# A change to a kernel

A Trainium2 kernel in Tile for eight cores. Each change is traced through the code before it is run; then its result is given, and at the end why.

## The inputs

From the reference program:

~~~python
kernel_name = 'mk_perceiver_d1_seqx_r8_101271'
~~~

The reference program's inputs, by name, type and shape, before any split over the cores:

~~~text
x: bfloat16 [2, 128, 256]
ctx_2048: bfloat16 [2, 2048, 256]
L0_xattn_Wq: bfloat16 [256, 256]
L0_xattn_Wk: bfloat16 [256, 256]
L0_xattn_Wv: bfloat16 [256, 256]
L0_attn_W_qkv: bfloat16 [256, 768]
L0_attn_b_qkv: bfloat16 [768]
L0_attn_W_out: bfloat16 [256, 256]
L0_attn_b_out: bfloat16 [256]
L0_ffn_gate_w: bfloat16 [64, 256]
L0_ffn_w_gate_up: bfloat16 [64, 352, 256]
L0_ffn_w_down: bfloat16 [64, 256, 176]
L0_ffn_ws_gate_up: bfloat16 [704, 256]
L0_ffn_ws_down: bfloat16 [256, 352]
~~~

## The kernel

This version passes the check below.

~~~python
import math
import concourse.bass as bass
from concourse import mybir
from concourse.bass import MemoryType
from concourse.masks import make_identity
from contextlib import ExitStack
BF = mybir.dt.bfloat16
F32 = mybir.dt.float32
ACT = mybir.ActivationFunctionType
ALU = mybir.AluOpType
AX = mybir.AxisListType
ET = mybir.EngineType
HG = ("core_b", "hbm")
ALL8 = ("core_a", "core_b", "hbm")
def input_shard_spec():
    return {
        "x": ("core_a", None, None),
        "ctx_2048": ("core_a", None, None),
        "L0_xattn_Wk": (HG, None),
        "L0_xattn_Wv": (HG, None),
        "L0_attn_W_qkv": (None, HG),
        "L0_attn_b_qkv": (HG,),
        "L0_ffn_w_gate_up": (ALL8, None, None),
        "L0_ffn_w_down": (ALL8, None, None),
    }
def bc(ap, axis, n):
    ap = ap.unsqueeze(axis)
    shape = list(ap.shape)
    shape[axis] = n
    return ap.to_broadcast(shape)
def kernel(tc, ins, outs):
    with ExitStack() as es:
        _kernel(tc, ins, outs, es)
def _kernel(tc, ins, outs, es):
    nc = tc.nc
    full = lambda h: h[tuple(slice(None) for _ in h.shape)]
    ins = {n: full(h) for n, h in ins.items()}
    out = full(outs[0])
    x_d, ctx_d = ins["x"], ins["ctx_2048"]
    groups = [list(range(8))]
    cst = es.enter_context(tc.tile_pool(name="cst", bufs=1))
    wrk = es.enter_context(tc.tile_pool(name="wrk", bufs=2))
    es.enter_context(tc.manual_schedule(engines={ET.PE, ET.Activation, ET.DVE, ET.SP, ET.Pool}))
    xs = cst.tile([128, 256], BF, name="xs")
    wkv = cst.tile([128, 2, 128], BF, name="wkv")
    wq = cst.tile([128, 2, 256], BF, name="wq")
    ctxT = cst.tile([128, 2, 2048], BF, name="ctxT")
    starts, chunks = [0, 2, 4, 8, 12], [2, 2, 4, 4, 4]
    def load_ctx(t, n):
        r = slice(t * 128, (t + n) * 128)
        nc.sync.dma_start_transpose(out=ctxT[:, :, r], in_=ctx_d[0, r, :])
    nc.scalar.dma_start(out=wq[:], in_=ins["L0_xattn_Wq"].rearrange("(o p) d -> p o d", p=128))
    nc.scalar.preload_act_table_set("natural_log_exp_and_others")
    nc.sync.dma_start(out=xs[:], in_=x_d[0])
    nc.sync.dma_start(out=wkv[:, 1, :], in_=ins["L0_xattn_Wv"].rearrange("r (h d) -> (r h) d", h=2))
    nc.gpsimd.dma_start(out=wkv[:, 0, :], in_=ins["L0_xattn_Wk"].rearrange("r (h d) -> (r h) d", h=2))
    load_ctx(0, 4)
    load_ctx(4, 4)
    load_ctx(8, 8)
    ps = es.enter_context(tc.tile_pool(name="ps", bufs=1, space=MemoryType.PSUM))
    cnt = [0, 0, 0]
    def bk(b, shape, dt=F32):
        cnt[0] += 1
        return ps.tile(shape, dt, name=f"b{b}_{cnt[0]}", offset=2048 * b, bufs=1)
    def ps_s():
        cnt[1] += 1
        return bk(2 * ((cnt[1] + 1) % 2), [128, 2, 512])
    def ps_tr(shape, dt=BF):
        cnt[2] += 1
        return bk(4 + cnt[2] % 2, shape, dt)
    def ps_pj(shape):
        return bk(6, shape)
    ones = cst.tile([128, 128], BF, name="ones")
    nc.vector.memset(ones[:], 1.0)
    eps5 = cst.tile([128, 1], F32, name="eps5")
    nc.vector.memset(eps5[:], 1e-5)
    eps6 = cst.tile([128, 1], F32, name="eps6")
    nc.vector.memset(eps6[:], 1e-6)
    qh = cst.tile([128, 544], BF, name="qh")
    nc.vector.memset(qh[:], 0.0)
    pid = nc.vector.partition_id()
    grp = pid % 4
    bat = pid // 4
    idf = cst.tile([128, 128], F32, name="idf")
    make_identity(nc, idf[:])
    idb = cst.tile([128, 128], BF, name="idb")
    acc = bk(7, [128, 2, 128])
    def warm(n):
        for _ in range(n):
            nc.tensor.matmul(
                acc[:, 0, :], lhsT=ones[:], rhs=ones[:], start=True, stop=True, skip_group_check=True
            )
    pid_pe = nc.tensor.partition_id()
    bat_pe = pid_pe // 4
    grp_pe = pid_pe % 4
    warm(14)
    wgu_d = ins["L0_ffn_w_gate_up"]
    guT = cst.tile([128, 2, 2, 1408], BF, name="guT")
    wd = cst.tile([128, 2, 8, 176], BF, name="wd")
    wqkv = cst.tile([128, 2, 192], BF, name="wqkv")
    wout = cst.tile([64, 4, 256], BF, name="wout")
    bout = cst.tile([128, 256], BF, name="bout")
    bqkv = cst.tile([128, 192], BF, name="bqkv")
    gw = cst.tile([64, 256], BF, name="gw")
    sguT = cst.tile([128, 2, 704], BF, name="sguT")
    sd = cst.tile([128, 2, 384], BF, name="sd")
    for j in range(2):
        for g in range(2):
            nc.sync.dma_start(
                out=wqkv[64 * g + 32 * j : 64 * g + 32 * j + 32],
                in_=ins["L0_attn_W_qkv"].rearrange("(j k g c) n -> j g c k n", j=2, k=2, g=2)[j, g],
            )
    dr = es.enter_context(tc.tile_pool(name="dr", bufs=1, space=MemoryType.DRAM))
    gun = cst.tile([128, 2, 2816], BF, name="gun")
    nc.sync.dma_start_transpose(out=gun[:], in_=wgu_d.rearrange("e f d -> (e f) d"))
    nc.sync.dma_start_transpose(out=sguT[:], in_=ins["L0_ffn_ws_gate_up"])
    nc.sync.dma_start(out=wout[:], in_=ins["L0_attn_W_out"].rearrange("(g p) n -> p g n", p=64))
    nc.sync.dma_start(out=bqkv[:], in_=ins["L0_attn_b_qkv"].partition_broadcast(128))
    nc.sync.dma_start(out=bout[:], in_=ins["L0_attn_b_out"].partition_broadcast(128))
    nc.sync.dma_start(out=gw[:], in_=ins["L0_ffn_gate_w"])
    for hh in range(2):
        nc.sync.dma_start(
            out=wd[:, hh], in_=ins["L0_ffn_w_down"][:, hh * 128 : (hh + 1) * 128, :].rearrange("e p f -> p e f")
        )
    wsd = ins["L0_ffn_ws_down"].rearrange("(k p) f -> p k f", p=128)
    nc.sync.dma_start(out=sd[:, :, 0:256], in_=wsd[:, :, 0:256])
    nc.sync.dma_start(out=sd[:, :, 288:384], in_=wsd[:, :, 256:352])
    guv = guT[:].rearrange("p k s (e j i) -> p k s i (e j)", e=8, j=16)
    vaug = cst.tile([128, 16, 8, 32], BF, name="vaug")
    for v in range(4):
        nc.gpsimd.memset(vaug[:, 4 * v : 4 * v + 4, :, 8:9], 1.0)
    nc.gpsimd.memset(sd[:, :, 256:288], 0.0)
    qz = cst.tile([128, 4, 512], BF, name="qz")
    nc.gpsimd.memset(qz[:], 0.0)
    vs = cst.tile([128, 4, 17], BF, name="vs")
    qk = cst.tile([128, 2, 4, 32], BF, name="qk")
    wc = cst.tile([128, 2, 192], BF, name="wc")
    st1 = wrk.tile([128, 6], F32, name="st1")
    mv1 = wrk.tile([128, 2], F32, name="mv1")
    nc.vector.bn_stats(st1[:], xs[:])
    nc.vector.bn_aggr(mv1[:], st1[:])
    nc.vector.tensor_copy(idb[:], idf[:])
    xc = wrk.tile([128, 256], BF, name="xc")
    nc.vector.tensor_scalar(xc[:], xs[:], mv1[:, 0:1], None, op0=ALU.subtract)
    epsq = wrk.tile([128, 1], F32, name="epsq")
    def cp(eng, o, i):
        nc.vector.tensor_copy(o, i) if eng == "v" else nc.scalar.copy(o, i)
    kT = cst.tile([128, 8, 128], BF, name="kT")
    U = [dict() for _ in range(5)]
    def stepB(u, pk, t0=0, t1=9):
        for t in range(t0, min(t1, chunks[u])):
            c = (starts[u] + t) * 128
            for k in range(2):
                nc.tensor.matmul(
                    pk[:, t, :], lhsT=ctxT[:, k, c : c + 128], rhs=wkvT[:, k, :], start=(k == 0), stop=(k == 1)
                )
        U[u]["pk"] = pk
    def kview(t, n, s):
        return t.rearrange("p n (h d s) -> p (n h) d s", h=8, s=2)[:, :, :, s]
    def stepB2(u):
        n = chunks[u]
        kv = wrk.tile([128, 4, 128], BF, name="kv")
        nc.vector.tensor_copy(kv[:, 0:n], U[u]["pk"][:, 0:n])
        U[u]["kv"] = kv
    def stepC(u):
        s, n = starts[u], chunks[u]
        kv = U[u]["kv"][:, 0:n]
        ksq = wrk.tile([128, 32, 8], F32, name="ksq")
        nc.gpsimd.tensor_tensor(ksq[:, 0 : 8 * n], kview(kv, n, 0), kview(kv, n, 0), op=ALU.mult)
        nc.gpsimd.tensor_copy(vaug[:, s : s + n, :, 0:8].rearrange("p n h d -> p (n h) d"), kview(kv, n, 1))
        U[u]["ksq"] = ksq
    def stepD(u):
        n = chunks[u]
        ssk = wrk.tile([128, 32], F32, name="ssk", bufs=5)
        nc.vector.tensor_reduce(ssk[:, 0 : 8 * n], U[u]["ksq"][:, 0 : 8 * n], axis=AX.X, op=ALU.add)
        U[u]["ssk"] = ssk
    def stepE(u):
        m = 8 * chunks[u]
        lnk = wrk.tile([128, 32], F32, name="lnk")
        nc.scalar.activation(lnk[:, 0:m], U[u]["ssk"][:, 0:m], ACT.Ln, bias=eps6[:], scale=0.125)
        rk = wrk.tile([128, 32], F32, name="rk", bufs=5)
        nc.scalar.activation(rk[:, 0:m], lnk[:, 0:m], ACT.Exp, scale=-0.5)
        U[u]["rk"] = rk
    def stepF(u, src):
        m = 8 * chunks[u]
        kh = wrk.tile([128, 32, 8], BF, name="kh", bufs=5)
        nc.vector.tensor_tensor(kh[:, 0:m], src, bc(U[u]["rk"][:, 0:m], 2, 8), op=ALU.mult)
        U[u]["kh"] = kh
    def stepG(u):
        s, n = starts[u], chunks[u]
        pkt = bk({1: 4, 2: 4, 3: 5, 4: 5}[u], [128, n // 2, 128], BF)
        khf = U[u]["kh"][:].rearrange("p a d -> p (a d)")
        for t in range(n // 2):
            nc.tensor.transpose(pkt[:, t, :], khf[:, t * 128 : (t + 1) * 128], idb[:])
        nc.vector.tensor_copy(kT[:, s // 2 : (s + n) // 2, :], pkt[:])
    def lnk(u):
        m = 8 * chunks[u]
        U[u]["lnk"] = wrk.tile([128, 32], F32, name="lnk")
        nc.scalar.activation(U[u]["lnk"][:, 0:m], U[u]["ssk"][:, 0:m], ACT.Ln, bias=eps6[:], scale=0.125)
    def rk(u):
        m = 8 * chunks[u]
        U[u]["rk"] = wrk.tile([128, 32], F32, name="rk", bufs=5)
        nc.scalar.activation(U[u]["rk"][:, 0:m], U[u]["lnk"][:, 0:m], ACT.Exp, scale=-0.5)
    wqT = cst.tile([128, 2, 2, 32], BF, name="wqT")
    pwq = bk(0, [128, 4, 32])
    for k in range(2):
        for o in range(2):
            nc.tensor.matmul(
                pwq[:, 2 * k + o, :], lhsT=wq[:, o, k * 128 : (k + 1) * 128], rhs=idb[:, bass.ds(grp_pe * 32, 32)],
                start=True, stop=True,
            )
    p = bk(4, [128, 2, 128], BF)
    for v in range(2):
        nc.tensor.transpose(p[:, v, :], wkv[:, v, :], idb[:])
    pxc = bk(1, [128, 2, 128], BF)
    for k in range(2):
        nc.tensor.transpose(pxc[:, k, :], xc[:, k * 128 : (k + 1) * 128], idb[:])
    warm(4)
    nc.vector.tensor_copy(wqT[:].rearrange("p k o c -> p (k o) c"), pwq[:])
    nc.vector.tensor_scalar(epsq[:], mv1[:, 1:2], 1e-5, 1e-6, op0=ALU.add, op1=ALU.mult)
    xcT = cst.tile([128, 2, 128], BF, name="xcT")
    nc.vector.tensor_copy(xcT[:], pxc[:])
    wkvT = cst.tile([128, 2, 128], BF, name="wkvT")
    nc.scalar.copy(wkvT[:].rearrange("p k (v r) -> p v r k", v=2), p[:].rearrange("p v (r k) -> p v r k", k=2))
    pq = bk(1, [128, 64])
    for k in range(2):
        nc.tensor.matmul(
            pq[:], lhsT=xcT[:, k, :], rhs=wqT[:, k].rearrange("p o c -> p (o c)"), start=(k == 0), stop=(k == 1)
        )
    sq = wrk.tile([128, 64], F32, name="sq")
    nc.scalar.activation(sq[:], pq[:], ACT.Square)
    ssq = wrk.tile([128, 8], F32, name="ssq")
    nc.vector.tensor_reduce(ssq[:], sq[:].rearrange("p (h d) -> p h d", d=8), axis=AX.X, op=ALU.add)
    rq = wrk.tile([128, 8], F32, name="rq")
    pk0 = bk(2, [128, 2, 128])
    stepB(0, pk0)
    pk1 = bk(6, [128, 2, 128])
    stepB(1, pk1)
    def ksqa(u, pk):
        ksq_ = wrk.tile([128, 32, 8], F32, name="ksq")
        m = 8 * chunks[u]
        nc.scalar.activation(ksq_[:, 0:m], kview(pk[:], chunks[u], 0), ACT.Square)
        U[u]["ksq"] = ksq_
    ksqa(0, pk0)
    lnq = wrk.tile([128, 8], F32, name="lnq")
    nc.scalar.activation(lnq[:], ssq[:], ACT.Ln, bias=epsq[:], scale=0.125)
    nc.scalar.activation(rq[:], lnq[:], ACT.Exp, scale=-0.5)
    ksqa(1, pk1)
    stepD(0)
    pk2 = bk(5, [128, 4, 128])
    stepB(2, pk2)
    lnk(0)
    for c in range(2):
        nc.vector.tensor_tensor(
            qh[:].rearrange("p (h x) -> p h x", x=136)[:, :, 64 * c : 64 * c + 64].rearrange(
                "p h (o y) -> p o h y", o=2
            )[:, :, :, 0:8],
            pq[:].rearrange("p (o h d) -> p o h d", o=2, d=8),
            bc(rq[:].rearrange("p (o h) -> p o h", o=2), 3, 8), op=ALU.mult,
        )
    pqT = [bk(0, [128, 2, 128], BF), bk(3, [128, 2, 128], BF)]
    for c in range(4):
        nc.tensor.transpose(pqT[c // 2][:, c % 2, :], qh[:, 128 * c : 128 * c + 128], idb[:])
    rk(0)
    ksqa(2, pk2)
    qbd = cst.tile([128, 4, 128], BF, name="qbd")
    qbdf = qbd[:].rearrange("p h q -> p (h q)")
    def kcopy(u):
        U[u]["kk"] = kk = wrk.tile([128, 32, 8], BF, name="kk")
        nc.vector.tensor_copy(kk[:], kview(U[u]["pk"][:], 4, 0))
    def ksqr(u):
        U[u]["ksq"] = ksq = wrk.tile([128, 32, 8], BF, name="ksqb")
        nc.vector.tensor_tensor(ksq[:], U[u]["kk"][:], U[u]["kk"][:], op=ALU.mult)
    def vcopy(u):
        s, n = starts[u], chunks[u]
        nc.vector.tensor_copy(
            vaug[:, s : s + n, :, 0:8].rearrange("p n h d -> p (n h) d"), kview(U[u]["pk"][:], n, 1)
        )
    stepD(1)
    stepF(0, kview(pk0[:], 2, 0))
    lnk(1)
    nc.scalar.copy(qbd[:, 2:4], pqT[1][:])
    nc.vector.tensor_copy(qbd[:, 0:2], pqT[0][:])
    stepD(2)
    rk(1)
    pkt0 = bk(1, [128, 128], BF)
    nc.tensor.transpose(pkt0[:], U[0]["kh"][:].rearrange("p a d -> p (a d)")[:, 0:128], idb[:])
    nc.vector.tensor_copy(kT[:, 0, :], pkt0[:])
    lnk(2)
    rk(2)
    stepF(1, kview(pk1[:], 2, 0))
    vcopy(0)
    vcopy(1)
    warm(4)
    sps, pts = {}, {}
    def S(t):
        sp = ps_s()
        for j in range(2):
            r = 64 * (t % 2) + 32 * j
            if t < 2:
                nc.tensor.matmul(
                    sp[:, j, :], lhsT=kT[r : r + 32, t // 2, :], rhs=qbdf[r : r + 32, :], start=True, stop=True,
                    tile_position=(r, 0),
                )
            else:
                nc.tensor.matmul(sp[:, j, :], lhsT=kT[:, t // 2, :], rhs=qz[:, r // 32, :], start=True, stop=True)
        sps[t] = sp
    def E(t):
        pt = wrk.tile([128, 2, 4, 128], BF, name="p", bufs=4)
        nc.scalar.activation(pt[:].rearrange("p j h q -> p j (h q)"), sps[t][:], ACT.Exp, scale=float(8 ** -0.5))
        pts[t] = pt
    pv = acc[:, 0, 0:72].rearrange("p (j h d) -> p j h d", j=2, h=4)
    def PV(t):
        for j in range(2):
            for h in range(4):
                nc.tensor.matmul(
                    pv[:, j, h, :], lhsT=pts[t][:, j, h, :], rhs=vaug[:, t, 4 * j + h, 0:9],
                    start=(t == 0 and j == 0 and h == 0), stop=(t == 15), skip_group_check=True,
                )
    wdf = wd[:].rearrange("p h e f -> p h (e f)")
    wdT = cst.tile([128, 11, 256], BF, name="wdT")
    wsdT = cst.tile([128, 3, 256], BF, name="wsdT")
    gwT = cst.tile([128, 2, 64], BF, name="gwT")
    def trS(bank):
        p = bk(bank, [128, 3, 2, 128], BF)
        for c in range(3):
            for k in range(2):
                nc.tensor.transpose(p[:, c, k, :], sd[:, k, 128 * c : 128 * c + 128], idb[:])
        nc.scalar.copy(wsdT[:].rearrange("p c (k h) -> p c k h", k=2), p[:])
    def trG(bank):
        p = bk(bank, [128, 2, 64], BF)
        for k in range(2):
            nc.tensor.transpose(p[:, k, :], gw[:, k * 128 : (k + 1) * 128], idb[0:64, 0:64])
        nc.scalar.copy(gwT[:], p[:])
    x1 = cst.tile([128, 8, 64], BF, name="x1")
    def stepBh(u, h):
        if "pk" not in U[u]:
            U[u]["pk"] = bk({3: 6, 4: 4}[u], [128, 4, 128])
        stepB(u, U[u]["pk"], h, h + 1)
    def stepV(u, eng):
        s, n = starts[u], chunks[u]
        eng.tensor_copy(
            vaug[:, s : s + n, :, 0:8].rearrange("p n h d -> p (n h) d"), kview(U[u]["kv"][:, 0:n], n, 1)
        )
    def stepC2(u):
        n = chunks[u]
        ksq = wrk.tile([128, 32, 8], BF, name="ksqb")
        k_ = kview(U[u]["kv"][:, 0:n], n, 0)
        nc.vector.tensor_tensor(ksq[:, 0 : 8 * n], k_, k_, op=ALU.mult)
        U[u]["ksq"] = ksq
        stepV(u, nc.gpsimd)
    S(0)
    stepG(1)
    S(1)
    stepF(2, kview(pk2[:], 4, 0))
    for h in range(4):
        stepBh(3, h)
    stepG(2)
    for v in range(4):
        nc.gpsimd.tensor_copy(qz[32 * v : 32 * v + 32, v, :], qbdf[32 * v : 32 * v + 32, :])
    nc.gpsimd.memset(vs[:], 1.0)
    nc.gpsimd.memset(qk[:], 0.0)
    I32 = mybir.dt.int32
    def newton(u, eng):
        m = 8 * chunks[u]
        a = wrk.tile([128, 32], F32, name="nwa")
        eng.tensor_scalar(a[:, 0:m], U[u]["ssk"][:, 0:m], 0.125, 1e-6, op0=ALU.mult, op1=ALU.add)
        y = wrk.tile([128, 32], F32, name="rk", bufs=5)
        eng.tensor_scalar(
            y[:, 0:m].bitcast(I32), a[:, 0:m].bitcast(I32), -0.5, float(0x5F3759DF), op0=ALU.mult, op1=ALU.add
        )
        yield
        t = wrk.tile([128, 32], F32, name="nwt")
        for _ in range(2):
            eng.tensor_tensor(t[:, 0:m], y[:, 0:m], y[:, 0:m], op=ALU.mult)
            yield
            if eng is nc.vector:
                eng.scalar_tensor_tensor(t[:, 0:m], t[:, 0:m], -0.5, a[:, 0:m], op0=ALU.mult, op1=ALU.mult)
                yield
                eng.scalar_tensor_tensor(y[:, 0:m], t[:, 0:m], 1.5, y[:, 0:m], op0=ALU.add, op1=ALU.mult)
            else:
                eng.tensor_tensor(t[:, 0:m], t[:, 0:m], a[:, 0:m], op=ALU.mult)
                eng.tensor_scalar(t[:, 0:m], t[:, 0:m], -0.5, 1.5, op0=ALU.mult, op1=ALU.add)
                eng.tensor_tensor(y[:, 0:m], t[:, 0:m], y[:, 0:m], op=ALU.mult)
            yield
        U[u]["rk"] = y
    def run(g):
        for _ in g:
            pass
    def newton_v(u, v=None):
        for n, _ in enumerate(newton(u, nc.vector)):
            if n == 2 and v is not None:
                v()
    def compact(k, s):
        nc.vector.tensor_copy(
            guT[:, k, s].rearrange("p (e f) -> p e f", e=8),
            gun[:, k].rearrange("p (e s f) -> p s e f", e=8, s=2)[:, s],
        )
    pre = {
        5: lambda: stepG(3),
        9: lambda: stepG(4),
    }
    mid = {}
    post = {
        0: lambda: (kcopy(3), ksqr(3), stepD(3), vcopy(2), stepBh(4, 0)),
        1: lambda: (newton_v(3), stepF(3, U[3]["kk"][:]), stepBh(4, 1), norm_products(
            [(U[u]["ssk"], U[u]["rk"], 8 * chunks[u]) for u in range(4)] + [(ssq, rq, 8)], 0)),
        2: lambda: stepBh(4, 2),
        3: lambda: stepBh(4, 3),
        4: lambda: (kcopy(4), ksqr(4), stepD(4)),
        5: lambda: (newton_v(4, lambda: vcopy(3)), stepF(4, U[4]["kk"][:]), vcopy(4)),
        10: lambda: compact(0, 0),
        11: lambda: (compact(0, 1), compact(1, 0), weights(), consts()),
        12: lambda: center(),
        13: lambda: compact(1, 1),
    }
    z = cst.tile([128, 136], F32, name="z")
    def norm_products(terms, c):
        for s_, r_, m in terms:
            nc.gpsimd.tensor_tensor(z[:, c : c + m], s_[:, 0:m], r_[:, 0:m], op=ALU.mult)
            nc.gpsimd.tensor_tensor(z[:, c : c + m], z[:, c : c + m], r_[:, 0:m], op=ALU.mult)
            c += m
    def norm_check():
        zr = wrk.tile([128, 1], F32, name="zr")
        nc.vector.tensor_reduce(zr[:], z[:], axis=AX.X, op=ALU.max)
        zm = wrk.tile([1, 1], F32, name="zm")
        nc.gpsimd.tensor_reduce(zm[:], zr[:], axis=AX.C, op=ALU.max)
        bad = wrk.tile([1, 1], mybir.dt.int32, name="bad")
        nc.gpsimd.tensor_scalar(bad[:], zm[:, 0:1], 16.0, None, op0=ALU.is_gt)
        return nc.values_load(bad[:], engines=[ET.Pool], min_val=0, max_val=1)
    xown = cst.tile([128, 2, 32], BF, name="xown")
    selx = cst.tile([128, 16], BF, name="selx")
    def center():
        pw = bk(6, [128, 192])
        for k in range(2):
            nc.tensor.matmul(pw[:], lhsT=ones[:], rhs=wp[:, k].rearrange("p s c -> p (s c)"), start=(k == 0), stop=(k == 1))
        nc.vector.scalar_tensor_tensor(
            wc[:], bc(pw[:], 1, 2), -1.0 / 256, wp[:].rearrange("p k s c -> p k (s c)"), op0=ALU.mult, op1=ALU.add
        )
    def weights():
        for s in range(3):
            for k in range(2):
                nc.vector.tensor_scalar(
                    wp[:, k, s].rearrange("p (h d) -> p h d", h=4),
                    wqkv[:, k].rearrange("p (h c) -> p h c", h=4)[:, :, 16 * s : 16 * s + 16],
                    1.0 if s else 0.25, None, op0=ALU.mult,
                )
    def consts():
        for s in range(3):
            nc.vector.tensor_scalar(
                bq[:, s].rearrange("p (h d) -> p h d", h=4),
                bqkv[:].rearrange("p (h c) -> p h c", h=4)[:, :, 16 * s : 16 * s + 16],
                1.0 if s else 0.25, None, op0=ALU.mult,
            )
        nc.vector.tensor_copy(selx[:], idb[:, bass.ds(pid * 16, 16)])
        nc.vector.tensor_copy(xown[:], xs[:].rearrange("p (j c) -> p j c", j=2)[:, :, bass.ds(grp * 32, 32)])
        with nc.allow_low_precision(reason="0/1 mask"):
            nc.vector.tensor_reduce(selr[:], idf[:].rearrange("p (r a) -> p a r", r=8), axis=AX.X, op=ALU.add)
    wp = cst.tile([128, 2, 3, 64], BF, name="wp")
    bq = cst.tile([128, 3, 64], BF, name="bq")
    selr = cst.tile([128, 16], BF, name="selr")
    for t in range(16):
        E(t)
        if t == 12:
            unsafe = norm_check()
        if t in pre:
            pre[t]()
        if t + 2 < 16:
            S(t + 2)
        if t in mid:
            mid[t]()
        PV(t)
        if t in post:
            post[t]()
        if t == 10:
            cc1_ctx = tc.collective(replica_groups=groups, shared_outs=[x1[:]], sems=1)
            cc1 = cc1_ctx.__enter__()
            norm_products([(U[4]["ssk"], U[4]["rk"], 32)], 104)
    def max_attention():
        g = nc.gpsimd
        qd = dr.tile([64, 128], BF, name="qd")
        md = dr.tile([8, 16, 128], F32, name="md")
        me = dr.tile([8, 128], F32, name="me")
        nd = dr.tile([8, 9, 128], F32, name="nd")
        for o in range(2):
            for h in range(4):
                r = 32 * o + 8 * h
                g.dma_start(out=qd[r : r + 8, :], in_=qbd[r : r + 8, h, :])
        qB = cst.tile([128, 64, 128], BF, name="qB")
        g.dma_start(out=qB[:].rearrange("p c q -> p (c q)"), in_=qd[:].flatten().partition_broadcast(128))
        kall = cst.tile([128, 16, 8, 8], BF, name="kall")
        for u in range(5):
            s, n = starts[u], chunks[u]
            g.tensor_copy(kall[:, s : s + n], U[u]["kh"][:, 0 : 8 * n].rearrange("p (t h) d -> p t h d", h=8))
        base = cst.tile([128, 1], F32, name="base")
        g.memset(base[:], math.exp(8 ** -0.5))
        pr = cst.tile([128, 5, 16, 128], F32, name="pr")
        m1 = cst.tile([1, 128], F32, name="m1")
        mb = cst.tile([128, 128], F32, name="mb")
        n1 = cst.tile([1, 9, 128], F32, name="n1")
        sc, m16 = pr[:, 4], pr[0:16, 0]
        for h in range(8):
            for e in range(2):
                g.tensor_tensor(
                    pr[:, 0:4], bc(kall[:, :, h, 4 * e : 4 * e + 4].rearrange("p t d -> p d t"), 3, 128),
                    bc(qB[:, 8 * h + 4 * e : 8 * h + 4 * e + 4, :], 2, 16), op=ALU.mult,
                )
                g.tensor_tensor(pr[:, 0:2], pr[:, 0:2], pr[:, 2:4], op=ALU.add)
                if e:
                    g.tensor_tensor(sc, sc, pr[:, 0], op=ALU.add)
                    g.tensor_tensor(sc, sc, pr[:, 1], op=ALU.add)
                else:
                    g.tensor_tensor(sc, pr[:, 0], pr[:, 1], op=ALU.add)
            g.tensor_reduce(m16[0:1], sc, axis=AX.C, op=ALU.max)
            g.dma_start(out=md[h : h + 1], in_=m16[0:1])
            g.dma_start(out=m16[:, 0, :], in_=md[h])
            g.tensor_reduce(m1[:], m16[:, 0, :], axis=AX.C, op=ALU.max)
            g.dma_start(out=me[h : h + 1, :], in_=m1[:])
            g.dma_start(out=mb[:], in_=me[h, :].partition_broadcast(128))
            g.tensor_tensor(sc, sc, bc(mb[:], 1, 16), op=ALU.subtract)
            scf = sc.rearrange("p t q -> p (t q)")
            g.tensor_tensor(scf, base[:].to_broadcast([128, 2048]), scf, op=ALU.pow)
            for e in range(2):
                g.tensor_tensor(
                    pr[:, 0:4], bc(vaug[:, :, h, 4 * e : 4 * e + 4].rearrange("p t d -> p d t"), 3, 128),
                    bc(sc, 1, 4), op=ALU.mult,
                )
                w = 4 + e
                for n in (8, 4, 2, 1):
                    g.tensor_tensor(pr[:, 0:w, 0:n], pr[:, 0:w, 0:n], pr[:, 0:w, n : 2 * n], op=ALU.add)
                g.tensor_reduce(n1[:, 4 * e : 4 * e + w], pr[:, 0:w, 0], axis=AX.C, op=ALU.add)
            g.dma_start(out=nd[h : h + 1], in_=n1[:])
        num = cst.tile([128, 8, 9], F32, name="num")
        g.dma_start(out=num[:], in_=nd[:].rearrange("h d q -> q h d"))
        neg = cst.tile([128, 1], F32, name="neg")
        g.memset(neg[:], -1.0)
        g.tensor_tensor(num[:, :, 8], num[:, :, 8], neg[:].to_broadcast([128, 8]), op=ALU.pow)
        g.tensor_tensor(num[:, :, 0:8], num[:, :, 0:8], bc(num[:, :, 8], 2, 8), op=ALU.mult)
        g.tensor_tensor(
            mine[:].rearrange("p j (h d) -> p j h d", d=8), num[:, :, 0:8].rearrange("p (j h) d -> p j h d", j=2),
            xown[:].rearrange("p j (h d) -> p j h d", d=8), op=ALU.add,
        )
    def warmb(b, n):
        t = bk(b, [128, 128])
        for _ in range(n):
            nc.tensor.matmul(t[:], lhsT=ones[:], rhs=ones[:], start=True, stop=True)
    rden = wrk.tile([128, 2, 4], F32, name="rden")
    nc.vector.reciprocal(rden[:], pv[:, :, :, 8])
    o1 = wrk.tile([128, 2, 4, 8], F32, name="o1")
    nc.vector.tensor_tensor(
        o1[:].rearrange("p j h d -> p (j h) d"), pv[:, :, :, 0:8].rearrange("p j h d -> p (j h) d"),
        bc(rden[:].rearrange("p j h -> p (j h)"), 2, 8), op=ALU.mult,
    )
    mine = wrk.tile([128, 2, 32], BF, name="mine")
    nc.vector.tensor_tensor(
        mine[:], o1[:].rearrange("p j h d -> p j (h d)"),
        xown[:], op=ALU.add,
    )
    with tc.If(unsafe != 0):
        max_attention()
    (recv,) = cc1.sems
    inc = cc1.remote_dma_broadcast_einops(
        x1[:], mine[:].rearrange("p j c -> p (j c)"), remote_sem=recv, repeat="R p f -> S p R f"
    )
    cc1.wait_inc(recv, inc, acquire=[x1[:]])
    cc1_ctx.__exit__(None, None, None)
    banks = [4, 5, 6, 0, 1, 2, 3, 4, 5]
    def trans(blk, n, bank, eng):
        p = bk(bank, [128, n, 2, 128], BF)
        for a in range(n):
            for k in range(2):
                nc.tensor.transpose(p[:, a, k, :], blk(a, k), idb[:])
        return p
    def late_wd(i0, n, bank, eng):
        p = trans(lambda a, k: wdf[:, k, i0 + a :: 11], n, bank, eng)
        cp(eng, wdT[:, i0 : i0 + n, :].rearrange("p i (k h) -> p i k h", k=2), p[:])
    trS(4)
    late_wd(0, 3, 5, "v")
    trG(6)
    warmb(7, 6)
    warmb(7, 5)
    at = cst.tile([64, 8, 128], BF, name="at")
    cc2_ctx = tc.collective(replica_groups=groups, shared_outs=[at[:]], sems=1)
    cc2 = cc2_ctx.__enter__()
    def rstd_of(var, name):
        ln = wrk.tile([128, 1], F32, name="ln_" + name)
        nc.scalar.activation(ln[:], var, ACT.Ln, bias=eps5[:])
        r = wrk.tile([128, 1], F32, name="r_" + name)
        nc.scalar.activation(r[:], ln[:], ACT.Exp, scale=-0.5)
        return r
    x1o = x1[:, bass.ds(bat * 4, 4), :]
    p = bk(6, [128, 2, 128], BF)
    for k in range(2):
        nc.tensor.transpose(p[:, k, :], x1[:, bass.ds(bat_pe * 4 + 2 * k, 2), :].rearrange("p g c -> p (g c)"), idb[:])
    st2 = wrk.tile([128, 6], F32, name="st2")
    nc.vector.bn_stats(st2[:], x1o.rearrange("p g c -> p (g c)"))
    mv2 = wrk.tile([128, 2], F32, name="mv2")
    x1T = wrk.tile([128, 2, 128], BF, name="x1T")
    nc.scalar.copy(x1T[:], p[:])
    nc.vector.bn_aggr(mv2[:], st2[:])
    r2 = rstd_of(mv2[:, 1:2], "2")
    warmb(7, 5)
    pp = bk(4, [128, 192])
    for k in range(2):
        nc.tensor.matmul(pp[:], lhsT=x1T[:, k, :], rhs=wc[:, k, :], start=(k == 0), stop=(k == 1))
    nc.vector.scalar_tensor_tensor(
        qk[:].rearrange("p s h c -> p (s h) c")[:, :, 0:16], pp[:, 0:128].rearrange("p (h d) -> p h d", d=16), r2[:],
        bq[:, 0:2].rearrange("p s (h d) -> p (s h) d", d=16), op0=ALU.mult, op1=ALU.add,
    )
    warmb(7, 12)
    qkT = wrk.tile([128, 2, 128], BF, name="qkT")
    for s in range(2):
        pt_ = bk(5 + s, [128, 128], BF)
        nc.tensor.transpose(pt_[:], qk[:, s].rearrange("p h c -> p (h c)"), idb[:])
        cp("vs"[s], qkT[:, s, :], pt_[:])
    warmb(7, 7)
    qsT, ksT = qkT[:, 0, :], qkT[:, 1, :]
    nc.vector.scalar_tensor_tensor(
        vs[:, :, 0:16], pp[:, 128:192].rearrange("p (h d) -> p h d", d=16), r2[:],
        bq[:, 2].rearrange("p (h d) -> p h d", d=16), op0=ALU.mult, op1=ALU.add,
    )
    sc2 = []
    negm = wrk.tile([128, 4], F32, name="negm")
    pn = wrk.tile([128, 4, 128], BF, name="pn")
    pt = wrk.tile([128, 4, 128], BF, name="pt")
    for h in range(4):
        s = bk(h, [128, 128])
        sc2.append(s)
        r = 32 * h
        nc.tensor.matmul(s[:], lhsT=qsT[r : r + 16, :], rhs=ksT[r : r + 16, :], start=True, stop=True, tile_position=(r, 0))
    for h in range(4):
        src = sc2[h][:]
        nc.vector.tensor_reduce(negm[:, h : h + 1], src, axis=AX.X, op=ALU.max, negate=True)
        nc.scalar.activation(pn[:, h], src, ACT.Exp, bias=negm[:, h : h + 1])
    warmb(7, 8)
    px = []
    def px_init(b):
        px.append(bk(2 + b, [128, 256]))
        nc.tensor.matmul(
            px[b][:], lhsT=idb[:], rhs=x1[:, 4 * b : 4 * b + 4, :].rearrange("p g (j c) -> p j g c", j=2),
            start=True, stop=False,
        )
        nc.tensor.matmul(px[b][:], lhsT=idb[:], rhs=bout[:], start=False, stop=False)
    for h in range(4):
        pp_ = bk(4 + h % 3, [128, 128], BF)
        nc.tensor.transpose(pp_[:], pn[:, h], idb[:])
        nc.vector.tensor_copy(pt[:, h], pp_[:])
    px_init(0)
    pa = bk(0, [128, 4, 17])
    for h in range(4):
        nc.tensor.matmul(pa[:, h, :], lhsT=pt[:, h, :], rhs=vs[:, h, :], start=True, stop=True)
    px_init(1)
    warmb(1, 7)
    rs = wrk.tile([128, 4], F32, name="rs")
    nc.vector.reciprocal(rs[:], pa[:, :, 16])
    ao = wrk.tile([128, 4, 16], BF, name="ao")
    nc.vector.tensor_tensor(ao[:], pa[:, :, 0:16], bc(rs[:], 2, 16), op=ALU.mult)
    pao = bk(6, [64, 128], BF)
    nc.tensor.transpose(pao[:], ao[:].rearrange("p h d -> p (h d)"), idb[:])
    mine2 = wrk.tile([64, 128], BF, name="mine2")
    nc.vector.tensor_copy(mine2[:], pao[:])
    (recv,) = cc2.sems
    inc = cc2.remote_dma_broadcast_einops(at[:], mine2[:], remote_sem=recv, repeat="R p f -> S p R f")
    cc2.wait_inc(recv, inc, acquire=[at[:]])
    cc2_ctx.__exit__(None, None, None)
    late_wd(3, 4, 5, "s")
    late_wd(7, 4, 6, "v")
    warmb(7, 4)
    rv = cst.tile([128, 512], BF, name="rv")
    cc3_ctx = tc.collective(replica_groups=groups, shared_outs=[rv[:]], sems=1)
    cc3 = cc3_ctx.__enter__()
    for b in range(2):
        for g in range(4):
            nc.tensor.matmul(px[b][:], lhsT=at[:, 4 * b + g, :], rhs=wout[:, g, :], start=False, stop=(g == 3))
    xT = cst.tile([128, 2, 256], BF, name="xT")
    mv3 = cst.tile([128, 2, 2], F32, name="mv3")
    xn3 = cst.tile([128, 2, 256], BF, name="xn3")
    r3 = []
    for b in range(2):
        st3 = wrk.tile([128, 6], F32, name="st3")
        nc.vector.bn_stats(st3[:], px[b][:])
        nc.vector.bn_aggr(mv3[:, b, :], st3[:])
        r3.append(rstd_of(mv3[:, b, 1:2], "3"))
    nc.scalar.preload_act_table_set("silu_and_others")
    for b in range(2):
        nc.vector.tensor_scalar(
            xn3[:, b, :], px[b][:], mv3[:, b, 0:1], r3[b][:], op0=ALU.subtract, op1=ALU.mult
        )
    x2 = cst.tile([128, 2, 256], F32, name="x2")
    for b in range(2):
        nc.scalar.copy(x2[:, b, :], px[b][:])
    b0, b1 = bk(0, [128, 512]), bk(1, [128, 512])
    pl = [b0[:, 0:64], b1[:, 0:64]]
    warmb(5, 18)
    for b in range(2):
        pxt = bk(6 + b, [128, 2, 128], BF)
        for k in range(2):
            nc.tensor.transpose(pxt[:, k, :], xn3[:, b, k * 128 : (k + 1) * 128], idb[:])
        nc.vector.tensor_copy(xT[:, :, b * 128 : (b + 1) * 128], pxt[:])
        if b == 0:
            warmb(5, 3)
    def PL(b):
        for k in range(2):
            nc.tensor.matmul(
                pl[b], lhsT=xT[:, k, b * 128 : (b + 1) * 128], rhs=gwT[:, k, :], start=(k == 0), stop=(k == 1)
            )
    top = wrk.tile([128, 2, 8], F32, name="top")
    ntop = wrk.tile([128, 2], F32, name="ntop")
    th = wrk.tile([128, 2, 64], F32, name="th")
    ex = wrk.tile([128, 2, 64], F32, name="ex")
    s64 = wrk.tile([128, 2], F32, name="s64")
    s6 = wrk.tile([128, 2], F32, name="s6")
    w = wrk.tile([128, 2, 64], F32, name="w")
    hall = cst.tile([128, 11, 256], BF, name="hall")
    gus, sgs = {}, {}
    pairs = [[0, 1], [2, 3], [4, 5], [6, 7], [8, 9], [10]]
    def GU(n, bs=slice(0, 256), gs=(0, 1)):
        if n not in gus:
            gus[n] = bk([4, 6, 2][n % 3], [128, 2, 2, 256])
        for g in gs:
            for a, i in enumerate(pairs[n]):
                for k in range(2):
                    nc.tensor.matmul(
                        gus[n][:, g, a, bs], lhsT=guv[:, k, g, i], rhs=xT[:, k, bs], start=(k == 0), stop=(k == 1)
                    )
    def SI(n):
        sgs[n] = wrk.tile([128, 2, 256], BF, name="sg", bufs=3)
        m = len(pairs[n])
        nc.scalar.activation(sgs[n][:, 0:m], gus[n][:, 0, 0:m], ACT.Silu)
    us = {}
    def CU(n):
        us[n] = wrk.tile([128, 2, 256], BF, name="u", bufs=3)
        m = len(pairs[n])
        nc.scalar.copy(us[n][:, 0:m], gus[n][:, 1, 0:m])
    def UC(n):
        i, m = pairs[n][0], len(pairs[n])
        nc.gpsimd.tensor_tensor(us[n][:, 0:m], us[n][:, 0:m], bc(comb[:], 1, m), op=ALU.mult)
    pc = b1[:, 64:192].bitcast(BF).rearrange("p (b t) -> p b t", b=2)
    so = b0[:, 64:256].rearrange("p (g c t) -> p g c t", g=2, c=3)
    def SH():
        for g in range(2):
            for c in range(3):
                f = 352 * g + [0, 128, 224][c]
                for k in range(2):
                    nc.tensor.matmul(
                        so[:, g, c, :], lhsT=sguT[:, k, f : f + 128], rhs=xo[:, k].rearrange("p b t -> p (b t)"),
                        start=(k == 0), stop=(k == 1),
                    )
    def HU(n):
        i, m = pairs[n][0], len(pairs[n])
        nc.vector.tensor_tensor(hall[:, i : i + m, :], sgs[n][:, 0:m], us[n][:, 0:m], op=ALU.mult)
    def HC(n):
        i, m = pairs[n][0], len(pairs[n])
        nc.vector.tensor_tensor(hall[:, i : i + m, :], hall[:, i : i + m, :], bc(comb[:], 1, m), op=ALU.mult)
    x2s = cst.tile([128, 2, 2, 256], BF, name="x2s")
    nc.gpsimd.tensor_copy(x2s[:, 0], x2[:])
    nc.gpsimd.tensor_tensor(x2s[:, 1], x2[:], x2s[:, 0], op=ALU.subtract)
    PL(0)
    GU(0, slice(0, 128))
    PL(1)
    GU(0, slice(128, 256))
    xo = wrk.tile([128, 2, 2, 16], BF, name="xo")
    for b in range(2):
        nc.vector.max(top[:, b, :], pl[b])
        nc.vector.tensor_scalar(ntop[:, b : b + 1], top[:, b, 0:1], -0.5, None, op0=ALU.mult)
        nc.scalar.activation(th[:, b, :], pl[b], ACT.Tanh, bias=ntop[:, b : b + 1], scale=0.5)
    nc.vector.tensor_copy(xo[:], xT[:].rearrange("p k (b t) -> p k b t", b=2)[:, :, :, bass.ds(pid * 16, 16)])
    ys_ = []
    def DN(n):
        for i, b in [(i, b) for i in pairs[n] for b in range(2)] if n < 5 else [(i, b) for b in range(2) for i in pairs[n]]:
                nc.tensor.matmul(
                    ys_[b][:], lhsT=hall[:, i, b * 128 : (b + 1) * 128], rhs=wdT[:, i, :],
                    start=(i == 0), stop=(i == 10),
                )
    own = bass.ds(pid * 8, 8)
    no = wrk.tile([128, 2, 8], F32, name="no")
    nc.vector.tensor_scalar(no[:], th[:, :, own], -1.0, 1.0, op0=ALU.mult, op1=ALU.add)
    nc.vector.reciprocal(no[:], no[:])
    eo = wrk.tile([128, 2, 8], F32, name="eo")
    nc.vector.scalar_tensor_tensor(eo[:], th[:, :, own], 1.0, no[:], op0=ALU.add, op1=ALU.mult)
    cmb = wrk.tile([128, 2, 8, 16], BF, name="cmb")
    for b in range(2):
        nc.vector.scalar_tensor_tensor(
            cmb[:, b], bc(pl[b][:, own], 2, 16), top[:, b, 5:6], bc(eo[:, b], 2, 16), op0=ALU.is_ge, op1=ALU.mult
        )
    comb = cst.tile([128, 256], BF, name="comb")
    nth = wrk.tile([128, 2, 64], F32, name="nth")
    den = wrk.tile([128, 2], F32, name="den")
    rd = wrk.tile([128, 2], F32, name="rd")
    def divisor():
        nc.vector.tensor_scalar(nth[:], th[:], -1.0, 1.0, op0=ALU.mult, op1=ALU.add)
        yield
        for b in range(2):
            nc.vector.reciprocal(nth[:, b], nth[:, b])
            yield
        for b in range(2):
            nc.vector.scalar_tensor_tensor(
                ex[:, b, :], th[:, b, :], 1.0, nth[:, b, :], op0=ALU.add, op1=ALU.mult, accum_out=s64[:, b : b + 1]
            )
        yield
        for b in range(2):
            nc.vector.scalar_tensor_tensor(
                w[:, b, :], pl[b], top[:, b, 5:6], ex[:, b, :], op0=ALU.is_ge, op1=ALU.mult,
                accum_out=s6[:, b : b + 1],
            )
            yield
        nc.vector.scalar_tensor_tensor(den[:], s64[:], 1e-20, s6[:], op0=ALU.mult, op1=ALU.add)
        nc.vector.reciprocal(rd[:], den[:])
        yield
    div = divisor()
    for n in range(6):
        if n:
            GU(n)
        SI(n)
        CU(n)
        if n == 2:
            for b in range(2):
                nc.tensor.transpose(pc[:, b, :], cmb[:, b].rearrange("p e j -> p (e j)"), idb[:])
            HU(0)
            nc.vector.tensor_copy(comb[:], pc.rearrange("p b t -> p (b t)"))
            HC(0)
            UC(2)
            HU(1)
            next(div)
            HC(1)
            next(div)
            next(div)
            HU(2)
            next(div)
        if n == 3:
            UC(3)
        if n == 4:
            HU(4)
            HU(3)
            HC(4)
        if n == 5:
            HU(5)
            next(div)
            HC(5)
            next(div)
            next(div)
    ys_ += [bk(4, [128, 256]), bk(5, [128, 256])]
    for n in range(6):
        DN(n)
    SH()
    ys = wrk.tile([128, 2, 256], BF, name="ys")
    nc.vector.tensor_scalar(ys[:, 0], ys_[0][:], rd[:, 0:1], None, op0=ALU.mult)
    nc.scalar.activation(ys[:, 1], ys_[1][:], ACT.Copy, scale=rd[:, 1:2])
    ssg = wrk.tile([128, 3, 32], BF, name="ssg")
    nc.scalar.activation(ssg[:], so[:, 0], ACT.Silu)
    hs = wrk.tile([128, 3, 32], BF, name="hs")
    nc.vector.tensor_tensor(hs[:], ssg[:], so[:, 1], op=ALU.mult)
    (recv,) = cc3.sems
    inc = cc3.remote_dma_broadcast_einops(
        rv[:], ys[:].rearrange("p b h -> p (b h)"), remote_sem=recv, rearrange="R (S a) c -> S (R a) c", sizes={"a": 16}
    )
    cc3.wait_inc(recv, inc, acquire=[rv[:]])
    cc3_ctx.__exit__(None, None, None)
    fin = cst.tile([128, 512], BF, name="fin")
    cc4_ctx = tc.collective(replica_groups=groups, shared_outs=[fin[:]], sems=1)
    cc4 = cc4_ctx.__enter__()
    pr = [bk(6, [16, 256]), bk(7, [16, 256])]
    for b in range(2):
        for v in range(2):
            nc.tensor.matmul(pr[b][:], lhsT=selx[:], rhs=x2s[:, v, b, :], start=(v == 0), stop=False)
    for b in range(2):
        for c in range(3):
            nc.tensor.matmul(
                pr[b][:], lhsT=hs[:, c, 16 * b : 16 * b + 16], rhs=wsdT[:, c, :], start=False, stop=False
            )
    rsum = wrk.tile([16, 512], BF, name="rsum")
    for b in range(2):
        nc.tensor.matmul(pr[b][:], lhsT=selr[:], rhs=rv[:, 256 * b : 256 * b + 256], start=False, stop=True)
        cp("vs"[b], rsum[:, 256 * b : 256 * b + 256], pr[b][:])
    (recv,) = cc4.sems
    inc = cc4.remote_dma_broadcast_einops(fin[:], rsum[:], remote_sem=recv, repeat="R a c -> S (R a) c")
    cc4.wait_inc(recv, inc, acquire=[fin[:]])
    cc4_ctx.__exit__(None, None, None)
    nc.sync.dma_start(out=out.rearrange("b p h -> p b h"), in_=fin[:].rearrange("p (b h) -> p b h", b=2))
~~~

## The check

Each version is built for the chip and then run in the instruction-level simulator with its race detector on. The run must end, and the outputs must be finite and agree with the reference within bounds. A version can fail by a data race, a semaphore race, a deadlock, NaN or inf, wrong values, a read of memory that it has not written, or a refusal by the build. The simulator fills memory that was never written with NaN and refuses most reads of bytes that still belong to an earlier tile. Tile gives a tile its slot at its first write; tiles of one tag take their slots in the order in which the code first writes them, while other ready work may be reordered; a deadlock over slots is found when the kernel is built. The race detector takes semaphore waits and drains, with what follows from them, as order. Queue order serves between TensorE's matmuls and transposes, except in the row-tile case below; on another engine it does not order a compute instruction's write after an earlier compute instruction's read, whatever the distance. It also counts as data races, when nothing orders them, two engines on one PSUM bank and 32-partition quadrant, reads included; two matmuls from different row tiles of one tiling mode into one bank and quadrant; and two Pool instructions in which different Q7 cores both read or both write the same 16 partitions, the cores being counted from each operand's start partition. A wait on an engine's compute instruction covers its earlier compute instructions. Most reads of SBUF or PSUM bytes last written under another tensor's name are refused, padding included.

## Change 1, to the kernel above

~~~diff
--- before.py
+++ after.py
@@ -281,16 +281,12 @@
     lnk(1)
     nc.scalar.copy(qbd[:, 2:4], pqT[1][:])
     nc.vector.tensor_copy(qbd[:, 0:2], pqT[0][:])
-    stepD(2)
     rk(1)
     pkt0 = bk(1, [128, 128], BF)
     nc.tensor.transpose(pkt0[:], U[0]["kh"][:].rearrange("p a d -> p (a d)")[:, 0:128], idb[:])
     nc.vector.tensor_copy(kT[:, 0, :], pkt0[:])
-    lnk(2)
-    rk(2)
+    stepD(2)
     stepF(1, kview(pk1[:], 2, 0))
-    vcopy(0)
-    vcopy(1)
     warm(4)
     sps, pts = {}, {}
     def S(t):
@@ -349,17 +345,6 @@
         nc.vector.tensor_tensor(ksq[:, 0 : 8 * n], k_, k_, op=ALU.mult)
         U[u]["ksq"] = ksq
         stepV(u, nc.gpsimd)
-    S(0)
-    stepG(1)
-    S(1)
-    stepF(2, kview(pk2[:], 4, 0))
-    for h in range(4):
-        stepBh(3, h)
-    stepG(2)
-    for v in range(4):
-        nc.gpsimd.tensor_copy(qz[32 * v : 32 * v + 32, v, :], qbdf[32 * v : 32 * v + 32, :])
-    nc.gpsimd.memset(vs[:], 1.0)
-    nc.gpsimd.memset(qk[:], 0.0)
     I32 = mybir.dt.int32
     def newton(u, eng):
         m = 8 * chunks[u]
@@ -384,13 +369,23 @@
                 eng.tensor_tensor(y[:, 0:m], t[:, 0:m], y[:, 0:m], op=ALU.mult)
             yield
         U[u]["rk"] = y
+    def newton_v(u, fill):
+        for n, _ in enumerate(newton(u, nc.vector)):
+            if n in fill:
+                fill[n]()
+    S(0)
+    newton_v(2, {0: lambda: vcopy(0), 2: lambda: stepG(1)})
+    S(1)
+    stepF(2, kview(pk2[:], 4, 0))
+    for h in range(4):
+        stepBh(3, h)
+    for v in range(4):
+        nc.gpsimd.tensor_copy(qz[32 * v : 32 * v + 32, v, :], qbdf[32 * v : 32 * v + 32, :])
+    nc.gpsimd.memset(vs[:], 1.0)
+    nc.gpsimd.memset(qk[:], 0.0)
     def run(g):
         for _ in g:
             pass
-    def newton_v(u, v=None):
-        for n, _ in enumerate(newton(u, nc.vector)):
-            if n == 2 and v is not None:
-                v()
     def compact(k, s):
         nc.vector.tensor_copy(
             guT[:, k, s].rearrange("p (e f) -> p e f", e=8),
@@ -402,13 +397,14 @@
     }
     mid = {}
     post = {
-        0: lambda: (kcopy(3), ksqr(3), stepD(3), vcopy(2), stepBh(4, 0)),
-        1: lambda: (newton_v(3), stepF(3, U[3]["kk"][:]), stepBh(4, 1), norm_products(
+        0: lambda: (kcopy(3),),
+        1: lambda: (stepG(2), vcopy(1), ksqr(3), stepD(3), newton_v(3, {2: lambda: vcopy(2)}),
+            stepF(3, U[3]["kk"][:]), norm_products(
             [(U[u]["ssk"], U[u]["rk"], 8 * chunks[u]) for u in range(4)] + [(ssq, rq, 8)], 0)),
-        2: lambda: stepBh(4, 2),
-        3: lambda: stepBh(4, 3),
+        2: lambda: (stepBh(4, 0), stepBh(4, 1)),
+        3: lambda: (stepBh(4, 2), stepBh(4, 3)),
         4: lambda: (kcopy(4), ksqr(4), stepD(4)),
-        5: lambda: (newton_v(4, lambda: vcopy(3)), stepF(4, U[4]["kk"][:]), vcopy(4)),
+        5: lambda: (newton_v(4, {2: lambda: vcopy(3)}), stepF(4, U[4]["kk"][:]), vcopy(4)),
         10: lambda: compact(0, 0),
         11: lambda: (compact(0, 1), compact(1, 0), weights(), consts()),
         12: lambda: center(),
~~~

### Trace

1. Hunks in order.
- Hunk 1: `stepD(2)` moves below the pkt0 copy. `lnk(2)` and `rk(2)` go (ACT Ln/Exp, tags `lnk`, `rk`). `vcopy(0)` and `vcopy(1)` go from before `warm(4)`; they read pk0 (bank 2) and pk1 (bank 6) and write `vaug`.
- Hunk 2: the block of `S(0)`, `stepG(1)`, `S(1)`, `stepF(2)`, `stepBh(3, h)`, `stepG(2)` and the Pool fills moves below `newton`.
- Hunk 3: `newton_v(u, fill)` is defined earlier with a dict. `newton_v(2, {0: vcopy(0), 2: stepG(1)})` sits between `S(0)` and `S(1)`. `stepBh(3, 0..3)` (bank 6) and the Pool fills follow, without `stepG(2)`.
- Hunk 4: `post[0]` keeps only `kcopy(3)`. `post[1]` gets `stepG(2)`, `vcopy(1)`, `ksqr(3)`, `stepD(3)`, `newton_v(3, ...)` with `vcopy(2)`, `stepF(3)`. The `stepBh(4, ·)` calls (bank 4) move to `post[2]` and `post[3]`. `post[5]` uses the dict form.

2. `stepD(2)` and the `ksq` tag. With bufs=2, the tiles are ksq0, ksq1, ksq2, in the order `ksqa(0)`, `ksqa(1)`, `ksqa(2)`. ksq2 needs ksq0 read, and `stepD(0)` is written before `ksqa(2)`. Does the later `stepD(2)` hold up a fourth `ksq`? None follows, because `ksqr` uses tag `ksqb`. The move is harmless.

3. Who writes `U[2]["rk"]` now? `newton(2, nc.vector)` ends with `U[u]["rk"] = y`, and m = 8*4 = 32. It reads `U[2]["ssk"]`, written by `stepD(2)` earlier. `stepF(2, ...)` follows the whole generator. The yields run n=0 (after y), 1, 2, 3 in the first pass and 4, 5, 6 in the second; keys 0 and 2 both exist, so both fills fire. Tags `nwa` and `nwt` have two slots, used in turn by u=2, 3, 4 with each generator finished before the next starts. Tag `rk` has five slots for u=0..4. The Newton lines are the ones that already serve u=3, so the operand forms are unchanged. Numerically two Newton steps replace Ln/Exp, within bf16 noise.

4. `vcopy(0)`: it reads pk0 in bank 2. Which tile takes bank 2 next? `ps_s` gives bank 0 at cnt 1 and bank 2 at cnt 2: 2*((2+1)%2) = 2, spanning banks 2 and 3. That is `S(1)`, and the `vcopy(0)` fill comes before `S(1)` in the code. `stepF(0, kview(pk0...))` is earlier still. So pk0's last reader precedes the new tile's first write. `vaug` rows 0 and 1 are filled before `PV(0)`.

5. `stepG(1)` writes kT[:, 1] through bank 4 before the loop; its first use is `S(2)` at t=0. `stepG(2)`, now in `post[1]`, writes kT[:, 2:4]; its first use is `S(4)`, issued at t=2. Its bank 4 tile comes after pkt1, and `stepBh(4, 0)`, which takes bank 4 for pk4, is in `post[2]`, after it. All four stepBh(4) calls precede `kcopy(4)` in `post[4]`. Bank 4's sequence is consistent.

6. `vcopy(1)`: it fills `vaug` tiles 2 and 3; `PV(2)` runs at t=2, after `post[1]`, so the destination is in time. The source is `U[1]["pk"][:]`, and `stepB(1, pk1)` set that to `pk1 = bk(6, [128, 2, 128])`: offset 2048*6 = 12288, 1024 bytes. Which tile takes bank 6 next? `stepBh(3, h)` makes `U[3]["pk"] = bk({3: 6, 4: 4}[u], [128, 4, 128])`, the same offset, 2048 bytes, covering pk1 entirely. Its first matmul is in the `for h in range(4): stepBh(3, h)` loop before the main loop. Before the change, `vcopy(1)` stood ahead of that loop; now it stands in `post[1]`. So pk1's last reader comes after pk3's first writer.

7. Following it. pk3 obtains its place at its first write, the first matmul of `stepBh(3, 0)`. The place is free only once pk1 is released, and the release depends on all of pk1's accessors, its readers `ksqa(1)`, `stepF(1, ...)` and `vcopy(1)` among them. The engines are under `tc.manual_schedule(engines={PE, Activation, DVE, SP, Pool})`, so each keeps its written order.
- DVE: ..., `stepF(2)`, `kcopy(3)` (post[0]), the copy in `stepG(2)`, then `vcopy(1)`.
- `kcopy(3)` reads pk3, so it needs all `stepBh(3, ·)` matmuls.
- PE: `S(1)`, `stepBh(3, 0)` (needs pk1 released, hence `vcopy(1)`), `S(2)`, `PV(0)`, ..., the `stepG(2)` transposes.

Thus `stepBh(3)` waits for `vcopy(1)`, which is queued behind `kcopy(3)`, which waits for `stepBh(3)`. There is also a second ring: the `stepG(2)` copy ahead of `vcopy(1)` needs transposes queued on PE behind `stepBh(3)`. Could reordering break the ring? Moving `vcopy(1)` ahead of `kcopy(3)` would, but the manual schedule covers DVE and PE, so neither moves.

8. Could the ring instead surface as a read of another tile's bytes? That would need pk3 to be placed over pk1 without awaiting a later reader. Release counts every accessor, so the placement blocks first. The stale read stays the second possibility.

9. Remaining places. `vcopy(2)` reads pk2 in bank 5 within `newton_v(3)` in `post[1]`; bank 5's next tile is `stepG(3)` in `pre[5]`, and `PV(4)` comes later, so it is in time. `kcopy(3)` before `ksqr(3)` is kept. `norm_products` in `post[1]` reads `ssk` and `rk` for u=0..3, all made by then. The `qz` fills precede `S(2)`. The lambdas call `newton_v` and `vcopy`, both defined earlier.

10. Weighing. One fault stands, and it holds on every schedule: pk1's reader `vcopy(1)` is written after bank 6 is handed to pk3 and behind a DVE reader of pk3. The forecast is a slot deadlock found as the kernel is built; a refused read of bytes held by another tile ranks second.

Verdict before the run: it deadlocks (chance of passing: 3 in 100).

### Result

The version deadlocked.

~~~text
concourse.bass_interp.DeadlockException: Deadlock detected!
Tile b6_15_317 (needed by I-318, InstMatmult from kernel.py::154) is waiting for a slot of tag 'offset=12288 bytes=2048 bufs=1 align_bytes=32' of pool 'ps' (bufs=1); all of that tag's slots are held by b6_7_231.
If the tiles on a line above must be live at the same time, raise bufs= for their tag or give some of them another tag.
If tiles on the same bytes must be live at the same time, give one of them other bytes, for example with offset= or a larger ring window.
Core 0, ins I-319, InstMatmult from kernel.py::154 deadlocked waiting for instruction I-318, InstMatmult from kernel.py::154 to start in instruction I-319
Core 0, ins I-320, InstMatmult from kernel.py::154 deadlocked waiting for instruction I-319, InstMatmult from kernel.py::154 to start in instruction I-320
Core 0, ins I-324, InstMatmult from kernel.py::154 deadlocked waiting for instruction I-319, InstMatmult from kernels/tile_own_8
~~~

## Trying a fix

Steps 6 and 7 found this fault: b6_7_231 is pk1, and b6_15_317 is pk3, whose first matmul is I-318. The repair must give `vcopy(1)` a place before `stepBh(3, 0)`; directly after `stepF(2, ...)` suffices and leaves `stepG(2)` in `post[1]`.

~~~diff
--- before.py
+++ after.py
@@ -378,4 +378,5 @@
     S(1)
     stepF(2, kview(pk2[:], 4, 0))
+    vcopy(1)
     for h in range(4):
         stepBh(3, h)
@@ -399,5 +400,5 @@
     post = {
         0: lambda: (kcopy(3),),
-        1: lambda: (stepG(2), vcopy(1), ksqr(3), stepD(3), newton_v(3, {2: lambda: vcopy(2)}),
+        1: lambda: (stepG(2), ksqr(3), stepD(3), newton_v(3, {2: lambda: vcopy(2)}),
             stepF(3, U[3]["kk"][:]), norm_products(
             [(U[u]["ssk"], U[u]["rk"], 8 * chunks[u]) for u in range(4)] + [(ssq, rq, 8)], 0)),
~~~

All readers of pk1 now stand before pk3's first matmul and need nothing from it, so bank 6 is freed and `kcopy(3)` can follow. The second ring goes too, since the `stepG(2)` copy no longer precedes a reader of pk1. Banks 2, 4 and 5 were followed and show no late reader. What remains is a fault hidden by the build stop, such as the accuracy of the Newton result for chunk 2; chunks 3 and 4 already use it. Chance of passing: 91 in 100.

The patched version passed the check.

The run confirms that `vcopy(1)` ahead of `stepBh(3, h)` removes the deadlock and that no second fault stood behind it; the patched version was not run on a chip. The patch cures the fault for the check. It gives up one part of the change, the delay of `vcopy(1)` into the main loop. Its old place, between `stepF(1, ...)` and `warm(4)`, would also come before pk3's first write. No run tested either hunk alone. The "must" in the try is too strict: written after `stepBh(3, h)` but ahead of `kcopy(3)` and of the copy in `stepG(2)`, `vcopy(1)` would close no ring either, and `stepBh(3, 0)` would wait for it. That place was not run.

## Why change 1 failed

The deciding rule is that of tiles placed by offset which overlap: Tile keeps their first writes in program order, and each waits for the last use of the tiles written earlier on its bytes. The message shows the wait for the slot; that `vcopy(1)` is the missing reader follows from the code. Before the change, its place ahead of `warm(4)` put the last read of pk1 before pk3's first write. A later place alone would only make pk3 wait; it deadlocks here because `vcopy(1)` is queued on DVE behind work that itself waits for `stepBh(3, h)`.

On a chip. The build stops while the instructions are being ordered, so no program exists and nothing reaches a chip.

The trace in hindsight. The forecast was right: step 6 found the late reader of bank 6, and step 7 closed the ring through `kcopy(3)`. These are the deciding steps, and they hold. Recounted: 12288 for the offset, 1024 and 2048 bytes for the two tiles, yields 0 to 6.

Step 7 relied on `manual_schedule` keeping the written order, and steps 7 and 8 on the new tile waiting for every accessor of the old one. The reported deadlock agrees with both. Step 8's open doubt, a stale read instead of a block, is settled: the build blocked. The patched version clears step 3's Newton rsqrt for u=2 and step 5's later `stepG(2)`, since it keeps both. No second fault stood.

To carry over. When a change moves a read of a PSUM tile later under a manual schedule, find the next tile placed on any of its bytes, and check that the moved read does not depend on that tile's first write, whether through data or through the queue order of any engine. A read written after that first write is not a deadlock by itself; it becomes one when something ahead of it in its engine's queue waits for that write or for work queued behind it.
